# A change to a kernel

A Trainium2 kernel in raw Bass. Each change is traced through the code before it is run; then its result is given, and at the end why.

## The inputs

From the reference program:

~~~python
kernel_name = 'mk_gnn_preln_d2_gnn_r16_192b42'
~~~

The reference program's inputs, by name, type and shape:

~~~text
x: float32 [3125, 256]
src: int32 [100000]
dst: int32 [100000]
edge_attr_64: float32 [100000, 64]
edge_type_16: int32 [100000]
L0_gnn_W1: float32 [320, 256]
L0_gnn_b1: float32 [256]
L0_gnn_W2: float32 [256, 256]
L0_gnn_b2: float32 [256]
L0_gnn_Wg: float32 [320, 256]
L0_gnn_bg: float32 [256]
L0_gnn_gamma: float32 [256]
L0_gnn_beta: float32 [256]
L1_gnn_Wf: float32 [16, 256, 256]
L1_gnn_Wb: float32 [16, 256, 256]
L1_gnn_loop_weight: float32 [256, 256]
L1_gnn_forward_bias: float32 [256]
L1_gnn_backward_bias: float32 [256]
L1_gnn_self_bias: float32 [256]
~~~

## The kernel

This version passes the check below. Parts that the changes do not touch are left out, as marked.

~~~python
import concourse.bass as bass
from concourse import mybir
from contextlib import ExitStack
F32 = mybir.dt.float32
F32R = mybir.dt.float32r
I32 = mybir.dt.int32
ALU = mybir.AluOpType
ACT = mybir.ActivationFunctionType
AX = mybir.AxisListType
RMAX = bass.bass_isa.ReduceOp.max
P = 128
NODES, H, DE, RELS = 3125, 256, 64, 16
EDGES = 100000
NB = -(-NODES // P)
NPAD = NB * P
LAST = NODES - (NB - 1) * P
J = 4
SE = J * P
ST = -(-EDGES // SE)
COLS = ST * J
HK = H // P
AW = H + 2
NQ = RELS
EPS = 1e-5
NW = 11
XA = 10
TS = 4
OB = 6
SI = COLS // 8
# ... lines 30 to 33 left out
RG = 4
RI = P // RG
RR = COLS // RG
RP = ST // RG
GS = 4
QS = 24
# ... lines 40 to 42 left out
def gnn_program(nc, x, dst_l, src_l, typ_l, ea_t, W1, b1, W2, b2, Wg, bg, gamma, beta,
                Wrel, Wl, fbias, bbias, sbias, out):
    ptab = nc.dram_tensor("ptab", (NPAD, 2 * H), F32, kind="Internal").ap()
    proj = [nc.dram_tensor(f"proj{d}", (RELS * NPAD, H), F32, kind="Internal").ap() for d in range(2)]
    sorted1 = nc.dram_tensor("sorted1", (P, COLS), F32, kind="Internal").ap()
    sorted2 = nc.dram_tensor("sorted2", (P, COLS), F32, kind="Internal").ap()
    ctx = ExitStack()
    with ctx:
        def sb(name, shape, dt=F32):
            return ctx.enter_context(nc.sbuf_tensor(name, shape, dt))
        def pb(name, shape):
            return ctx.enter_context(nc.psum_tensor(name, shape, F32))
        def sem(name):
            return ctx.enter_context(nc.semaphore(name))
# ... lines 57 to 66 left out
        w2s = ws[:, 0, :, :].rearrange("p c (k f) -> p c k f", k=HK)
        wbs = ws[:, 1, :, :]
        bias_k = sb("bias_k", [P, 2, H], F32R)
        ones_k = sb("ones_k", [P, P], F32R)
        fbias_b = sb("fbias_b", [P, H])
        some = sb("some", [P, NB])
        brow = sb("brow", [P, 2 * H])
        gamma_b = sb("gamma_b", [P, H])
        beta_b = sb("beta_b", [P, H])
        sbias_b = sb("sbias_b", [P, H])
        ident = sb("ident", [P, P])
        iota = sb("iota", [P, P])
        base = sb("base", [P, NB])
        dst_f = sb("dst_f", [P, COLS])
        src_f = sb("src_f", [P, COLS])
        row_src = sb("row_src", [P, COLS], I32)
        src_t = sb("src_t", [P, COLS], I32)
        key = sb("key", [P, COLS])
        srt = sb("srt", [P, COLS])
        row_dst = sb("row_dst", [P, COLS], I32)
        tops = sb("tops", [P, 8 * S2])
        win = [sb(f"win{k}", [1, ST], I32) for k in range(2)]
        slot = sb("slot", [P, GS, J], I32)
        gslot = sb("gslot", [P, 2 * GS, J], I32)
        onehot = sb("onehot", [P, 3, J, P])
        fa = sb("fa", [P, 10240])
        pbuf = fa[:, 0:4096].rearrange("p (a j f) -> p a j f", a=2, j=J)
        gate = fa[:, 4096:6144].rearrange("p (a j f) -> p a j f", a=2, j=J)
        ea = fa[:, 8192:9216].rearrange("p (a e) -> p a e", a=2)
        dst_i, typ_i = (fa[:, n * COLS:(n + 1) * COLS].bitcast(I32) for n in range(2))
        wbraw = fa[:, 2400:2912]
        tstage = fa[:, 4096:4096 + TS * 512].rearrange("p (a f) -> p a f", a=TS)
        scr = [fa[:, 1568:1568 + COLS], fa[:, 3072:3072 + COLS]]
        w2raw = fa[:, 7232:7744]
        wtop = fa[:, 9216:10240].rearrange("p (k f) -> p k f", k=HK)
        bias_raw = fa[0:2, 6144:6144 + 2 * H].rearrange("p (d f) -> p d f", d=2)
        gbuf = fa[:, 0:GS * J * AW].rearrange("p (a j f) -> p a j f", a=GS, j=J)
        pstage = [fa[:, 4224 + n * 512:4736 + n * 512].rearrange("p (r f) -> p r f", r=2) for n in range(5)]
        wlraw = fa[:, 7232:7744]
        src_blk = fa[:, 7232:7232 + COLS]
        wraw = fa[:, 8192:10240].rearrange("p (a k r f) -> p a k r f", a=2, k=HK, r=2)
        wred = fa[:, 6800:6800 + 2 * ST].rearrange("p (a s) -> p a s", a=2)
        ohf = onehot[:, :, :, :].rearrange("p a j n -> p a (j n)")
        wex = [t.rearrange("p (a s) -> p a s", a=2) for t in (ohf[0:1, 1, 0:2 * ST], fa[0:1, 7624:7624 + 2 * ST])]
        wall = [t.rearrange("p (a s) -> p a s", a=2) for t in (ohf[:, 2, 0:2 * ST], fa[:, 7232:7232 + 2 * ST])]
        hr = sb("hr", [P, 16896], F32R)
        uT = hr[:, 0:4096].rearrange("p (a c k e) -> p a c k e", a=2, c=2, k=HK)
        eas = hr[:, 4096:5120].rearrange("p (a e) -> p a e", a=2)
        msg = hr[:, 5120:9216].rearrange("p (a c j f) -> p a c j f", a=2, c=2, j=J)
        onehot0 = hr[:, 9216:9216 + 3 * SE].rearrange("p (a j n) -> p a j n", a=3, j=J)
        hT = hr[:, 0:12800].rearrange("p (c k n) -> p c k n", c=2, k=HK)
        wsp = hr[:, 12800:16896].rearrange("p (a c k f) -> p a c k f", a=2, c=2, k=HK)
        wtops = hr[:, 12800:14848].rearrange("p (c k f) -> p c k f", c=2, k=HK)
        hTt = hr[:, 14848:15872].rearrange("p (a c k n) -> p a c k n", a=2, c=2, k=HK)
        slot_iota, slot_base = srt[:, 0:P].bitcast(I32), srt[:, P:P + NB].bitcast(I32)
        onehot2 = [t.rearrange("p (a j n) -> p a j n", j=J, n=P) for t in (fa[:, 8192:8192 + GS * SE], fa[:, 4224:4224 + 3 * SE])]
        PARTS = ((1, 0), (0, 1), (0, 0))
        pu = pb("pu", [P, HK, SE])
        pg = pb("pg", [P, J, H])
        pc = pb("pc", [P, J, H])
        pa = pb("pa", [P, 2, SE])
        pslots = [pu[:, 0, :], pu[:, 1, :], pg[:, 0:2, :].rearrange("p j f -> p (j f)"),
                  pg[:, 2:4, :].rearrange("p j f -> p (j f)"), pc[:, 0:2, :].rearrange("p j f -> p (j f)")]
        first_sums = [pu[:, 0, :], pu[:, 1, :], pg[:, 0:2, :].rearrange("p j f -> p (j f)"),
                      pg[:, 2:4, :].rearrange("p j f -> p (j f)")]
        second_sums = [pa[:, 0, :], pa[:, 1, :]]
        further_sums = pc[:, 0:2, :].rearrange("p j f -> p (j f)")
        iota_p = pc[:, 2, 0:P]
        s_memset = sem("s_memset")
        s_x = [sem(f"s_xin{k}") for k in range(2)]
        s_wt = sem("s_wt")
        s_wthi = sem("s_wthi")
# ... lines 139 to 153 left out
        s_eah = sem("s_eah")
        s_eal = sem("s_eal")
        s_ulo = sem("s_ulo")
        s_hhi = sem("s_hhi")
        s_whi = sem("s_whi")
        s_wlo = sem("s_wlo")
        s_h = [sem(f"s_h{k}") for k in range(3)]
        s_tr = [sem(f"s_tr{k}") for k in range(2)]
        s_hT = [sem(f"s_hT{k}") for k in range(2)]
        s_tab = sem("s_tab")
        s_tabc = sem("s_tabc")
        s_tabst = [sem(f"s_tabst{k}") for k in range(TS)]
        s_wmm = [sem(f"s_wmm{k}") for k in range(2)]
        s_wall = [sem(f"s_wall{k}") for k in range(2)]
        s_win = [sem(f"s_win{k}") for k in range(2)]
        s_ready = sem("s_ready")
        s_sort = sem("s_sort")
        s_step = sem("s_step")
        s_out1 = sem("s_out1")
        s_in1 = sem("s_in1")
        s_out2 = sem("s_out2")
        s_plan = sem("s_plan")
        s_rows = sem("s_rows")
        s_gath = [[sem(f"s_gath{k}_{h}") for h in range(GS if k else 2)] for k in range(3)]
        s_back = sem("s_back")
        s_ea = [sem(f"s_ea{k}") for k in range(2)]
        s_u = sem("s_u")
        s_relu = sem("s_relu")
        s_g = sem("s_g")
        s_gsum = sem("s_gsum")
        s_gate = sem("s_gate")
        s_core = sem("s_core")
        s_msg = sem("s_msg")
        s_mhi = sem("s_mhi")
        s_mlo = sem("s_mlo")
        s_oh = [sem(f"s_oh{k}") for k in range(3)]
        s_agg = [sem(f"s_agg{k}") for k in range(3)]
        s_add = [sem(f"s_add{k}") for k in range(3)]
        s_xoh = [sem(f"s_xoh{k}") for k in range(3)]
        s_xadd = [sem(f"s_xadd{k}") for k in range(3)]
        s_soh = sem("s_soh")
        s_sagg = sem("s_sagg")
        s_sadd = sem("s_sadd")
        s_done = [None] + [sem(f"s_done{k}") for k in (1, 2)]
        s_rows2 = sem("s_rows2")
        s_xagg = [sem(f"s_xagg{k}") for k in range(3)]
        s_self = sem("s_self")
        s_selfadd = sem("s_selfadd")
        s_zero = [sem(f"s_zero{k}") for k in range(2)]
        s_wrel = [sem(f"s_wrel{k}") for k in range(2)]
        s_proj = sem("s_proj")
# ... lines 205 to 211 left out
        def past(s, n):
            return not isinstance(s, int) or s >= n
        def evacuate(eng, copy, q, b):
            n = b % 5
            eng.wait_ge(s_proj, NB * q + b + 1)
            if b >= 5:
                eng.wait_ge(s_pst[n], 16 * (5 * q + b // 5))
            elif past(q, 1):
                eng.wait_ge(s_pst[n], 16 * 5 * q)
            copy(pstage[n].rearrange("p r f -> p (r f)"), pslots[n]).then_inc(s_pev[n], 1)
        def supertiles(eng):
            yield 0, 0, 0
            yield 1, 1, 0
            with eng.Fori(0, ST // 2 - 1) as i:
                yield 2 * i + 2, 0, i + 1
                yield 2 * i + 3, 1, i + 1
        def windows_of(eng, k, s, n):
            _, words = nc.values_load_multi_w_load_instructions(
                win[k][0:1, bass.ds(s, n)], engines=(eng.engine,), min_val=0, max_val=(1 << 24) - 1,
                skip_runtime_bounds_check_because="the program packs them")
            return [(bounded(eng, w & 31), bounded(eng, (w >> 5) & 31), (w >> 10) & 0x3FFF) for w in words]
        def bounded(eng, v):
            return eng.snap(nc.s_assert_within(v, 0, NB - 1, skip_runtime_bounds_check_because="they are blocks' numbers"))
        def quads(eng):
            for n in range(GS):
                yield n, n, 0
            with eng.Fori(1, ST // GS) as i:
                for n in range(GS):
                    yield GS * i + n, n, i
        def eights(eng):
            for n in range(GS):
                yield n, n, 0, n
            with eng.Fori(0, ST // (2 * GS)) as i:
                for n in range(2 * GS):
                    yield 2 * GS * i + GS + n, n % GS, 2 * i + 1 + n // GS, (GS + n) % (2 * GS)
        @block.sync
        def _(sp):
            for c, (b0, b1_) in enumerate(((0, XA), (XA, NB - 1))):
                sp.dma_start(res[:, b0:b1_, :], x[b0 * P:b1_ * P, :].rearrange("(b p) f -> p b f", p=P)).then_inc(s_x[c], 16)
            sp.wait_ge(s_xzero, 1)
            sp.dma_start(res[0:LAST, NB - 1, :], x[(NB - 1) * P:NODES, :]).then_inc(s_xlast, 16)
            for t, a in ((gamma_b, gamma), (beta_b, beta), (sbias_b, sbias), (fbias_b, fbias)):
                sp.dma_start(t[:, :], a.to_broadcast([P, H])).then_inc(s_w, 16)
            for b in range(NB):
                sp.wait_ge(s_tabc, b + 1)
                sp.dma_start(ptab[b * P:(b + 1) * P, :], tstage[:, b % TS, :]).then_inc(s_tabst[b % TS], 16)
            sp.wait_ge(s_tab, NB)
            sp.wait_ge(s_ready, 1)
            for s, par, pair in supertiles(sp):
                if past(s, 2):
                    sp.wait_ge(s_eal, s - 1)
                for h in range(2):
                    sp.dma_start(ea[h * DE:(h + 1) * DE, par, :],
                                 ea_t[bass.ds(s, 1), :, :].rearrange("o d e -> (o d) e")).then_inc(s_ea[par], 16)
            wv = Wrel.rearrange("(q r) (k p) f -> q p k r f", r=2, p=P)
            pv = [proj[d].rearrange("(q r b p) f -> q p b r f", r=2, b=NB, p=P) for d in range(2)]
            def load_weights(q, par):
                for kk in range(HK):
                    sp.dma_start(wraw[:, par, kk, :, :],
                                 wv[bass.ds(q, 1), :, kk, :, :].rearrange("q p r f -> (q p) r f")).then_inc(s_wrel[par], 16)
            def store_projections(q, d):
                for b in range(NB):
                    n = b % 5
                    sp.wait_ge(s_pev[n], 5 * q + b // 5 + 1)
                    sp.dma_start(pv[d][bass.ds(q - d * (NQ // 2), 1), :, b, :, :].rearrange("q p r f -> (q p) r f"),
                                 pstage[n]).then_inc(s_pst[n], 16)
            def relations(i, d, last=False):
                for u in range(2):
                    q = 2 * i + u
                    store_projections(q, d)
                    if not last:
                        sp.wait_ge(s_wlo, q + 1)
                        load_weights(q + 2, u)
            sp.wait_ge(s_core, ST)
            load_weights(0, 0)
            load_weights(1, 1)
            sp.wait_ge(s_add[0], ST)
            sp.dma_start(wlraw.rearrange("p (k f) -> p k f", k=HK), Wl.rearrange("(k p) f -> p k f", p=P)).then_inc(s_w2, 16)
            with sp.Fori(0, NQ // 4) as i:
# ... lines 291 to 306 left out
            with sp.Fori(NQ // 4 + 2, NQ // 2 - 1) as i:
                relations(i, 1)
            relations(NQ // 2 - 1, 1, last=True)
            for n in range(5):
                sp.wait_ge(s_pst[n], 16 * 5 * NQ)
# ... lines 312 to 318 left out
        def _(pool):
# ... lines 320 to 325 left out
            def reduce_windows(k):
                pool.wait_ge(s_wmm[k], 1)
                nc.gpsimd.partition_all_reduce(wall[k].rearrange("p a s -> p (a s)"),
                                               wred.rearrange("p a s -> p (a s)"), P, RMAX).then_inc(s_wall[k], 1)
# ... lines 330 to 336 left out
            for s, n, rnd in quads(pool):
# ... lines 338 to 342 left out
                for j in range(J):
                    pool.indirect_dma_start(pbuf[:, n % 2, j, :], None, ptab[:, :],
                                            bass.IndirectOffsetOnAxis(ap=slot[:, n, j:j + 1], axis=0)
                                            ).then_inc(s_gath[0][n % 2], 16)
            pool.wait_ge(s_zero[0], 1)
            for k in (1, 2):
                if k == 2:
                    reduce_windows(1)
                for n in range(5):
                    pool.wait_ge(s_pst[n], 16 * 5 * (NQ // 2) * k)
                for s, n, rnd, at in (eights(pool) if k == 1 else ((s, n, rnd, n) for s, n, rnd in quads(pool))):
                    if past(s, GS):
                        pool.wait_ge(s_done[k], s - GS + 1)
# ... lines 356 to 359 left out
                    for j in range(J):
                        pool.indirect_dma_start(gbuf[:, n, j, 0:H], None, proj[k - 1][:, :],
                                                bass.IndirectOffsetOnAxis(ap=gslot[:, at, j:j + 1], axis=0)
                                                ).then_inc(s_gath[k][n], 16)
        @block.scalar
        def _(act):
            def sqrt_var(k, b0=0, b1_=NB):
                act.wait_ge(s_var[k], 1 + (b0 > 0))
                nc.scalar.activation(rstd[:, b0:b1_], mv[:, b0:b1_, 1], ACT.Sqrt, bias=eps_t[:, 0:1]).then_inc(s_std[k], 1)
            def normalise(k, b, src, func):
                if b == 0:
                    act.wait_ge(s_norm[k], 1)
                elif k == 0 and b == XA:
                    act.wait_ge(s_norm[k], 2)
                nc.scalar.activation(acc[:, b, 0:H], src[:, b, 0:H], func, bias=nmr[:, b:b + 1],
                                     scale=rstd[:, b:b + 1]).then_inc(s_h[k], 1)
# ... lines 376 to 380 left out
                act.dma_start(t[:, :], a).then_inc(s_idx, 16)
            for n, w in enumerate((W1, Wg)):
                for h in range(2):
                    act.dma_start(wbraw[h * DE:(h + 1) * DE, n * H:(n + 1) * H], w[H:H + DE, :]).then_inc(s_w, 16)
            act.dma_start(w2raw.rearrange("p (k f) -> p k f", k=HK), W2.rearrange("(k p) f -> p k f", p=P)).then_inc(s_w, 16)
            for d, bias in enumerate((b2, bbias)):
                act.dma_start(bias_raw[:, d, :], bias.to_broadcast([2, H])).then_inc(s_w, 16)
            def table_high(b):
                act.wait_ge(s_tr[0], b + 1)
                if b >= 2:
                    act.wait_ge(s_tab, b - 1)
                nc.scalar.copy(hTt[:, b % 2, 0, :, :], pa[:, b % 2, 0:H].rearrange("p (k n) -> p k n", k=HK)).then_inc(s_thi, 1)
            act.wait_ge(s_wt, 64)
            nc.scalar.copy(wtops[:, 0, :, :], wtop).then_inc(s_wthi, 1)
            sqrt_var(0, 0, XA)
            normalise(0, 0, res, ACT.Relu)
            normalise(0, 1, res, ACT.Relu)
            for b in range(NB):
                if b == 6:
                    sqrt_var(0, XA, NB)
                if b + 2 < NB:
                    normalise(0, b + 2, res, ACT.Relu)
                table_high(b)
            def features_high(s, par, pair):
                act.wait_ge(s_ea[par], 32 * (pair + 1))
                if past(s, 2):
                    act.wait_ge(s_u, s - 1)
                    act.wait_ge(s_g, s - 1)
                nc.scalar.copy(eas[:, par, :], ea[:, par, :]).then_inc(s_eah, 1)
            def relu_high(s, par):
                act.wait_ge(s_u, s + 1)
                if past(s, 2):
                    act.wait_ge(s_core, s - 1)
                for k in range(HK):
                    last = nc.scalar.activation(uT[:, par, 0, k, :], pu[:, k, :], ACT.Relu)
                last.then_inc(s_relu, 1)
            def gates(s, par):
                act.wait_ge(s_gsum, s + 1)
                nc.scalar.activation(gate[:, par, :, :], gate[:, par, :, :], ACT.Sigmoid).then_inc(s_gate, 1)
            def messages_high(s, par):
                act.wait_ge(s_msg, s + 1)
                if past(s, 2):
                    act.wait_ge(s_add[0], s - 1)
                nc.scalar.copy(msg[:, par, 0, :, :], gate[:, par, :, :]).then_inc(s_mhi, 1)
            def take_plan(s, n):
                nc.scalar.copy(slot[:, n:n + 2, :].rearrange("p a c -> p (a c)"),
                               src_t[:, bass.ds(J * s, 2 * J)]).then_inc(s_plan, 1)
            def l0_quad(r, first=False, last=False):
                for u in range(GS):
                    if u == 0:
# ... lines 431 to 441 left out
            features_high(0, 0, 0)
            l0_quad(0, first=True)
            with act.Fori(1, ST // GS - 1) as r:
                l0_quad(r)
            l0_quad(ST // GS - 1, last=True)
            messages_high(ST - 1, 1)
            sqrt_var(1)
# ... lines 449 to 451 left out
            def transposed_high(b):
                act.wait_ge(s_tr[1], b + 1)
                nc.scalar.copy(hT[:, 0, :, b * P:(b + 1) * P],
                               pa[:, b % 2, 0:H].rearrange("p (k n) -> p k n", k=HK)).then_inc(s_hhi, 1)
# ... lines 456 to 459 left out
            transposed_high(NB - 1)
            def relations(i, next_i, every=False):
                for u in range(2):
                    if next_i is True or u == 0:
                        weights_high(2 * i + u + 1, 1 - u, i + u)
                    for b in range(NB):
                        if every or b % 5 % 2 == 0:
                            evacuate(act, nc.scalar.copy, 2 * i + u, b)
            def weights_high(q, par, half):
                act.wait_ge(s_wrel[par], 16 * HK * (half + 1))
                if past(q, 2):
                    act.wait_ge(s_proj, NB * (q - 1))
                nc.scalar.copy(wsp[:, par, 0, :, :].rearrange("p k f -> p (k f)"),
                               wraw[:, par, :, :, :].rearrange("p k r f -> p (k r f)")).then_inc(s_whi, 1)
            weights_high(0, 0, 0)
            relations(0, True, every=True)
            with act.Fori(1, NQ // 4) as i:
                relations(i, True, every=True)
            with act.Fori(NQ // 4, NQ // 2 - 1) as i:
                relations(i, True)
            relations(NQ // 2 - 1, False)
            def take_rows2(s, n, rnd):
                for h in (n, n + 1):
                    if past(rnd, 1):
                        act.wait_ge(s_gath[2][h], 16 * J * rnd)
                    else:
                        act.wait_ge(s_gath[1][h], 16 * J * (ST // GS))
                nc.scalar.copy(gslot[:, n:n + 2, :].rearrange("p a j -> p (a j)"),
                               row_dst[:, bass.ds(J * s, 2 * J)]).then_inc(s_rows2, 1)
            act.wait_ge(s_wmm[1], 1)
            for n in range(0, GS, 2):
# ... lines 491 to 494 left out
            with act.Fori(1, ST // GS) as i:
                for n in range(0, GS, 2):
                    take_rows2(GS * i + n, n, i)
        @block.tensor
        def _(pe):
            def transposes(k, b):
                pe.wait_ge(s_h[2 * k], b + 1)
                if b >= 2:
                    pe.wait_ge(s_hT[k], b - 1)
                for kk in range(HK):
                    last = nc.tensor.transpose(pa[:, b % 2, kk * P:(kk + 1) * P], acc[:, b, kk * P:(kk + 1) * P], ident[:, :])
                last.then_inc(s_tr[k], 1)
            def table(b):
                pe.wait_ge(s_hT[0], b + 1)
                if b >= 2:
                    pe.wait_ge(s_tabc, b - 1)
                for n, (a, c) in enumerate(PARTS):
                    for kk in range(HK):
                        last = nc.tensor.matmul(pu[:, b % 2, :], hTt[:, b % 2, a, kk, :], wtops[:, c, kk, :],
                                                start=(n == kk == 0), stop=(n == 2 and kk == HK - 1))
                last.then_inc(s_tab, 1)
            def own(b):
                pe.wait_ge(s_hT[1], b + 1)
                if b >= 2:
                    pe.wait_ge(s_selfadd, b - 1)
                for n, (a, c) in enumerate(PARTS):
                    for kk in range(HK):
                        last = nc.tensor.matmul(pu[:, b % 2, 0:H], hT[:, a, kk, b * P:(b + 1) * P], w2s[:, c, kk, :],
                                                start=(n == kk == 0), stop=(n == 2 and kk == HK - 1))
                last.then_inc(s_self, 1)
            pe.wait_ge(s_memset, 1)
            transposes(0, 0)
            pe.wait_ge(s_wtlo, 1)
            for b in range(NB):
                if b + 1 < NB:
                    transposes(0, b + 1)
                table(b)
            pe.wait_ge(s_tabc, NB)
            pe.wait_ge(s_ready, 1)
            def edge_products(s, par, pair):
                pe.wait_ge(s_eal, s + 1)
                if past(s, 1):
                    pe.wait_ge(s_gsum, s)
                for j in range(J):
                    for c in (1, 0):
                        last = nc.tensor.matmul(pg[:, j, :], eas[:, par, j * P:(j + 1) * P], wbs[:, c, H:2 * H],
                                                start=(c == 1), stop=(c == 0))
                last.then_inc(s_g, 1)
                if past(s, 1):
                    pe.wait_ge(s_ulo, s)
                for kk in range(HK):
                    for c in (1, 0):
                        nc.tensor.matmul(pu[:, kk, :], wbs[:, c, kk * P:(kk + 1) * P], eas[:, par, :], start=(c == 1), stop=False)
                pe.wait_ge(s_gath[0][par], 16 * J * (pair + 1))
                for kk in range(HK):
                    for j in range(J):
                        last = nc.tensor.matmul(pu[:, kk, j * P:(j + 1) * P], pbuf[:, par, j, kk * P:(kk + 1) * P],
                                                ident[:, :], is_transpose=True, start=False, stop=(j == J - 1))
                last.then_inc(s_u, 1)
            def core(s, par):
                pe.wait_ge(s_ulo, s + 1)
                if past(s, 1):
                    pe.wait_ge(s_msg, s)
                for jj in range(0, J, 2):
                    nc.tensor.matmul(pc[:, jj:jj + 2, :], ones_k[:, :], bias_k[:, 0:1, :].to_broadcast([P, 2, H]),
                                     start=True, stop=False)
                    for j in (jj, jj + 1):
                        for n, (a, c) in enumerate(PARTS):
                            for kk in range(HK):
                                last = nc.tensor.matmul(pc[:, j, :], uT[:, par, a, kk, j * P:(j + 1) * P], w2s[:, c, kk, :],
                                                        start=False, stop=(j == jj + 1 and n == 2 and kk == HK - 1))
                last.then_inc(s_core, 1)
            def products(k, bank, at, parts, width):
                keys = onehot if k else onehot0
                todo = [(j, rows) for rows in parts for j in range(J)]
                for n, (j, rows) in enumerate(todo):
                    last = nc.tensor.matmul(pa[:, bank, 0:width], keys[:, at, j, :], rows[:, j, :],
                                            start=(n == 0), stop=(n == len(todo) - 1))
                return last
            def sum_edges(k, s, par, rows, arrived, width, w):
                lo, hi, wx = w
                pe.wait_ge(s_oh[k], s + 1)
                pe.wait_ge(*arrived)
                if past(s, 2):
                    pe.wait_ge(s_add[k], s - 1)
                pe.wait_ge(s_xadd[k], wx + lo + 1)
                products(k, par, par, rows, width).then_inc(s_agg[k], 1)
            def sum_further(k, par, rows, width, w):
                lo, hi, wx = w
                with pe.If(hi > lo):
                    with pe.Fori(lo + 1, hi + 1) as b:
                        pe.wait_ge(s_xadd[k], wx + b)
                        pe.wait_ge(s_xoh[k], wx + b)
                        products(k, 1 - par, 2, rows, width).then_inc(s_xagg[k], 1)
            def sum_messages(s, par, w):
                sum_edges(0, s, par, [msg[:, par, c, :, :] for c in (1, 0)], (s_mlo, s + 1), H, w)
            def sum_messages_further(par, w):
                sum_further(0, par, [msg[:, par, c, :, :] for c in (1, 0)], H, w)
            def sum_projections(k, s, n, rnd, w):
                sum_edges(k, s, n % 2, [gbuf[:, n, :, :]], (s_gath[k][n], 16 * J * (rnd + 1)), AW, w)
                sum_further(k, n % 2, [gbuf[:, n, :, :]], AW, w)
            def sum_backward(s, n, rnd, w):
                lo, hi, wx = w
                def products2(out, at):
                    for j in range(J):
                        last = nc.tensor.matmul(out[:, 0:AW], onehot2[at // GS][:, at % GS, j, :], gbuf[:, n, j, :],
                                                start=(j == 0), stop=(j == J - 1))
                    return last
                pe.wait_ge(s_oh[2], s + 1)
                pe.wait_ge(s_gath[2][n], 16 * J * (rnd + 1))
# ... lines 605 to 620 left out
            pe.wait_ge(s_win[0], 1)
            def l0_pair(i, first=False):
                w = ([None] if first else []) + windows_of(pe, 0, 2 * i - 3 + first, 3 - first)
                for u in range(2):
                    edge_products(2 * i + u, u, i)
                    if w[u] is not None:
                        sum_messages_further(1 - u, w[u])
                    core(2 * i - 1 + u, 1 - u)
                    sum_messages(2 * i - 2 + u, u, w[u + 1])
            l0_pair(1, first=True)
            with pe.Fori(2, ST // 2) as i:
                l0_pair(i)
# ... lines 633 to 644 left out
            def project(q, u, b, d):
                n = b % 5
                if b >= 5 or past(q, 1):
                    pe.wait_ge(s_pev[n], 5 * q + b // 5)
                if d:
                    nc.tensor.matmul(pslots[n].rearrange("p (r f) -> p r f", r=2), ones_k[:, :],
                                     bias_k[:, 1:2, :].to_broadcast([P, 2, H]), start=True, stop=False)
                for m, (a, c) in enumerate(PARTS):
                    for kk in range(HK):
                        last = nc.tensor.matmul(pslots[n], hT[:, a, kk, b * P:(b + 1) * P], wsp[:, u, c, kk, :],
                                                start=(not d and m == 0 and kk == 0), stop=(m == 2 and kk == HK - 1))
                last.then_inc(s_proj, 1)
            def forward_relations(i):
                for u in range(2):
                    pe.wait_ge(s_wlo, 2 * i + u + 1)
                    for b in range(NB):
                        project(2 * i + u, u, b, 0)
# ... lines 662 to 684 left out
        def _(dve):
            n_link = [0]
            def link(ins):
                n_link[0] += 1
                ins.then_inc(s_dve, 1)
                dve.wait_ge(s_dve, n_link[0])
            def ln_statistics(k, src, b0=0, b1_=NB):
                for b in range(b0, b1_):
                    last = nc.vector.bn_stats(stats[:, b, :], src[:, b, 0:H])
                link(last)
                for b in range(b0, b1_):
                    last = nc.vector.bn_aggr(mv[:, b, :], stats[:, b, :])
                last.then_inc(s_var[k], 1)
            def ln_scales(k, b0=0, b1_=NB):
                dve.wait_ge(s_std[k], 1 + (b0 > 0))
                link(nc.vector.reciprocal(rstd[:, b0:b1_], rstd[:, b0:b1_]))
                nc.vector.scalar_tensor_tensor(out=nmr[:, b0:b1_], in0=mv[:, b0:b1_, 0], scalar=-1.0, in1=rstd[:, b0:b1_],
                                               op0=ALU.mult, op1=ALU.mult).then_inc(s_norm[k], 1)
            def evacuate_hT(k, b):
                dve.wait_ge(s_tr[k], b + 1)
                pt = pa[:, b % 2, 0:H].rearrange("p (k n) -> p k n", k=HK)
                if k == 0:
                    dve.wait_ge(s_thi, b + 1)
                    nc.vector.tensor_tensor(hTt[:, b % 2, 1, :, :], pt, hTt[:, b % 2, 0, :, :], ALU.subtract).then_inc(s_hT[k], 1)
                else:
                    cols = slice(b * P, (b + 1) * P)
                    dve.wait_ge(s_hhi, b + 1)
                    nc.vector.tensor_tensor(hT[:, 1, :, cols], pt, hT[:, 0, :, cols], ALU.subtract).then_inc(s_hT[k], 1)
            def add_own(b):
                dve.wait_ge(s_self, b + 1)
                last = nc.vector.scalar_tensor_tensor(out=res[:, b, :], in0=pu[:, b % 2, 0:H], scalar=2.0,
                                                      in1=res[:, b, :], op0=ALU.mult, op1=ALU.add)
                last.then_inc(s_selfadd, 1)
            def window_extremes(k, blk):
                v = blk.rearrange("p (s j) -> p s j", j=J)
                nc.vector.tensor_reduce(wred[:, 0, :], v, AX.X, ALU.max)
                link(nc.vector.tensor_reduce(wred[:, 1, :], v, AX.X, ALU.min))
                nc.vector.tensor_scalar(wred[:, 1, :], wred[:, 1, :], -1.0, None, ALU.mult).then_inc(s_wmm[k], 1)
            def windows(k):
# ... lines 724 to 730 left out
                link(nc.vector.tensor_tensor_scan(count, extra, extra, float(NB), ALU.add, ALU.bypass))
                link(nc.vector.tensor_tensor(count, count, extra, ALU.subtract))
                link(nc.vector.scalar_tensor_tensor(out=count, in0=count, scalar=float(-k), in1=first_neg, op0=ALU.add, op1=ALU.add))
                link(nc.vector.scalar_tensor_tensor(out=count, in0=count, scalar=32.0, in1=last, op0=ALU.mult, op1=ALU.add))
                nc.vector.scalar_tensor_tensor(out=win[k][:, :], in0=count, scalar=32.0, in1=first_neg,
                                               op0=ALU.mult, op1=ALU.subtract).then_inc(s_win[k], 1)
            nc.vector.memset(res[:, NB - 1, :], 0.0).then_inc(s_xzero, 1)
            nc.vector.memset(bias_k[:, :, :].bitcast(F32), 0.0)
            link(nc.vector.memset(ones_k[:, :].bitcast(F32), 1.0))
            nc.vector.memset(eps_t[:, :], EPS)
            link(nc.vector.memset(ones_c[:, :], 1.0))
            def split(parts, raw):
                link(nc.vector.tensor_copy(parts[0], raw))
                nc.vector.tensor_tensor(parts[1], raw, parts[0], ALU.subtract)
            def split_row(parts, raw):
                link(nc.vector.tensor_copy(parts, raw))
                link(nc.vector.tensor_tensor(raw, raw, parts, ALU.subtract))
                link(nc.vector.tensor_scalar(parts, parts, ident[0:2, 0:1], None, ALU.mult))
                link(nc.vector.scalar_tensor_tensor(out=parts, in0=raw, scalar=ident[0:2, 1:2], in1=parts,
                                                    op0=ALU.mult, op1=ALU.add))
            def store_table(b):
                dve.wait_ge(s_tab, b + 1)
                if b >= TS:
                    dve.wait_ge(s_tabst[b % TS], 16 * (b // TS))
                nc.vector.tensor_tensor(tstage[:, b % TS, :], pu[:, b % 2, :], brow[:, :], ALU.add).then_inc(s_tabc, 1)
            dst_blk, key_i = row_src[:, :], key[:, :].bitcast(I32)
            def edge_blocks():
                dve.wait_ge(s_memset, 1)
                nc.vector.tensor_copy(base[:, :], slot_base)
                link(nc.vector.tensor_copy(iota[:, :], slot_iota))
                dve.wait_ge(s_idx, 48)
                link(nc.vector.tensor_scalar(dst_blk, dst_i, 7, None, ALU.logical_shift_right))
                nc.vector.tensor_copy(scr[0], dst_blk)
                link(nc.vector.tensor_copy(dst_f[:, :], dst_i))
            def edge_tables():
                nc.vector.tensor_copy(src_f[:, :], src_t[:, :])
                link(nc.vector.tensor_copy(scr[1], typ_i))
                link(nc.vector.tensor_scalar(scr[1], scr[1], float(NPAD), None, ALU.mult))
            def edge_rows():
                nc.vector.tensor_tensor(row_src[:, :], scr[1], src_f[:, :], ALU.add)
                link(nc.vector.tensor_tensor(row_dst[:, :], scr[1], dst_f[:, :], ALU.add))
            def edge_keys():
                link(nc.vector.tensor_scalar(key_i, src_t[:, :], 4096, 16, ALU.bitwise_or, ALU.logical_shift_left))
                link(nc.vector.tensor_tensor(key_i, key_i, row_dst[:, :], ALU.bitwise_or))
            dve.wait_ge(s_x[0], 16)
            ln_statistics(0, res, 0, XA)
            ln_scales(0, 0, XA)
            dve.wait_ge(s_wthi, 1)
            nc.vector.tensor_tensor(wtops[:, 1, :, :], wtop, wtops[:, 0, :, :], ALU.subtract).then_inc(s_wtlo, 1)
            for b in range(NB):
                evacuate_hT(0, b)
                if b >= 1:
                    store_table(b - 1)
                if b == 1:
                    edge_blocks()
                elif b == 2:
                    window_extremes(0, scr[0])
                elif b == 4:
                    dve.wait_ge(s_x[1], 16)
                    dve.wait_ge(s_xlast, 16)
                    ln_statistics(0, res, XA, NB)
                elif b == 6:
                    ln_scales(0, XA, NB)
                elif b == 8:
                    edge_tables()
                elif b == 11:
                    edge_rows()
                elif b == 14:
                    dve.wait_ge(s_w, 16 * NW)
                    split([wbs[:, c, :] for c in range(2)], wbraw)
            store_table(NB - 1)
            nc.vector.memset(ones_c[:, :], 1.0).then_inc(s_ready, 1)
            dve.wait_ge(s_ready, 1)
            def add_gathered(s, par, pair):
                dve.wait_ge(s_g, s + 1)
                dve.wait_ge(s_gath[0][par], 16 * J * (pair + 1))
                if past(s, 2):
                    dve.wait_ge(s_mlo, s - 1)
                nc.vector.tensor_tensor(gate[:, par, :, :], pg[:, :, :], pbuf[:, par, :, H:2 * H], ALU.add).then_inc(s_gsum, 1)
            def features_low(s, par):
                dve.wait_ge(s_eah, s + 1)
                low = slice(DE, 2 * DE)
                nc.vector.tensor_tensor(eas[low, par, :], ea[low, par, :], eas[low, par, :], ALU.subtract).then_inc(s_eal, 1)
            def relu_low(s, par):
                dve.wait_ge(s_relu, s + 1)
                nc.vector.scalar_tensor_tensor(out=uT[:, par, 1, :, :], in0=pu[:, :, :], scalar=0.0, in1=uT[:, par, 0, :, :],
                                               op0=ALU.max, op1=ALU.subtract).then_inc(s_ulo, 1)
            def one_hot(k, s, par, keys, w):
                lo, hi, wx = w
                if past(s, 2):
                    dve.wait_ge(s_agg[k], s - 1)
                compare(k, par, lo, s, keys).then_inc(s_oh[k], 1)
            def compare(k, at, b, s, keys):
                nodes = (iota_p if k else iota[:, :]).unsqueeze(1).to_broadcast([P, J, P])
                own_keys = keys[:, bass.ds(J * s, J)].unsqueeze(2).to_broadcast([P, J, P])
                return nc.vector.scalar_tensor_tensor(out=(onehot0, onehot, onehot2[at // GS])[k][:, at % GS, :, :], in0=nodes, scalar=base[:, bass.ds(b, 1)],
                                                      in1=own_keys, op0=ALU.add, op1=ALU.is_equal)
            def messages(s, par):
                dve.wait_ge(s_core, s + 1)
                dve.wait_ge(s_gate, s + 1)
                nc.vector.tensor_tensor(gate[:, par, :, :], gate[:, par, :, :], pc[:, :, :], ALU.mult).then_inc(s_msg, 1)
            def messages_low(s, par):
                dve.wait_ge(s_mhi, s + 1)
                if past(s, 2):
                    dve.wait_ge(s_add[0], s - 1)
                nc.vector.tensor_tensor(msg[:, par, 1, :, :], gate[:, par, :, :], msg[:, par, 0, :, :],
                                        ALU.subtract).then_inc(s_mlo, 1)
            def add_sums(k, s, par, keys, width, w):
                lo, hi, wx = w
                def add_block(b):
                    dve.wait_ge(s_add[k], s + 1)
                    dve.wait_ge(s_xadd[k], wx + b)
                    dve.wait_ge(s_xagg[k], wx + b)
                    t = acc[:, bass.ds(b, 1), 0:width].rearrange("p o f -> p (o f)")
                    nc.vector.tensor_tensor(t, t, pa[:, 1 - par, 0:width], ALU.add).then_inc(s_xadd[k], 1)
                with dve.If(hi > lo):
# ... lines 847 to 850 left out
                dve.wait_ge(s_agg[k], s + 1)
                t = acc[:, bass.ds(lo, 1), 0:width].rearrange("p o f -> p (o f)")
                nc.vector.tensor_tensor(t, t, pa[:, par, 0:width], ALU.add).then_inc(s_add[k], 1)
                with dve.If(hi > lo):
# ... lines 855 to 860 left out
            def compare2(s, n, w):
                lo, hi, wx = w
                if past(s, GS):
                    dve.wait_ge(s_agg[2], s - GS + 1)
                compare(2, n, lo, s, src_f).then_inc(s_oh[2], 1)
                if past(s, 2):
                    dve.wait_ge(s_sagg, s - 1)
                compare(2, GS + n % 2, bounded(dve, lo + 1), s, src_f).then_inc(s_soh, 1)
            def add2(s, n, w):
                lo, hi, wx = w
                def add(b, sums):
                    t = acc[:, bass.ds(b, 1), :].rearrange("p o f -> p (o f)")
                    return nc.vector.tensor_tensor(t, t, sums[:, 0:AW], ALU.add)
                dve.wait_ge(s_xadd[2], wx + lo + 2)
                if past(s, 1):
# ... lines 876 to 889 left out
            def add_first(s, par, w):
                lo, hi, wx = w
                dve.wait_ge(s_xadd[0], wx + lo + 1)
                if past(s, 1):
                    dve.wait_ge(s_add[0], s)
                dve.wait_ge(s_agg[0], s + 1)
                t = acc[:, bass.ds(lo, 1), 0:H].rearrange("p o f -> p (o f)")
                nc.vector.tensor_tensor(t, t, pa[:, par, 0:H], ALU.add).then_inc(s_add[0], 1)
                with dve.If(hi > lo):
                    compare(0, 2, bounded(dve, lo + 1), s, dst_f).then_inc(s_xoh[0], 1)
            def add_further(s, par, w):
                lo, hi, wx = w
                def add_block(b):
                    dve.wait_ge(s_add[0], s + 1)
                    dve.wait_ge(s_xadd[0], wx + b)
                    dve.wait_ge(s_xagg[0], wx + b)
                    t = acc[:, bass.ds(b, 1), 0:H].rearrange("p o f -> p (o f)")
                    nc.vector.tensor_tensor(t, t, pa[:, 1 - par, 0:H], ALU.add).then_inc(s_xadd[0], 1)
                with dve.If(hi > lo):
# ... lines 909 to 914 left out
            features_low(1, 1)
            split([w2s[:, c, :, :].rearrange("p k f -> p (k f)") for c in range(2)], w2raw)
            split_row(bias_k[0:2, :, :], bias_raw)
            nc.vector.memset(eps_t[:, :], EPS).then_inc(s_split, 1)
# ... lines 919 to 928 left out
            messages_low(0, 0)
            def l0_pair(i, first=False, last=False):
                w = ([None] if first else []) + windows_of(dve, 0, 2 * i - 3 + first, 4 - first)
                for u in range(2):
# ... lines 933 to 941 left out
                    messages_low(2 * i - 1 + u, 1 - u)
            l0_pair(1, first=True)
            with dve.Fori(2, ST // 2 - 1) as i:
                l0_pair(i)
            l0_pair(ST // 2 - 1, last=True)
            w = windows_of(dve, 0, ST - 3, 3)
            add_further(ST - 3, 1, w[0])
# ... lines 949 to 968 left out
            dve.wait_ge(s_w2, 16)
            split([w2s[:, c, :, :].rearrange("p k f -> p (k f)") for c in range(2)], wlraw)
            nc.vector.memset(gbuf[:, :, :, H:AW], 1.0)
            link(nc.vector.memset(ones_c[:, :], 1.0))
# ... lines 973 to 981 left out
            def weights_low(q, par):
                dve.wait_ge(s_whi, q + 1)
                nc.vector.tensor_tensor(wsp[:, par, 1, :, :].rearrange("p k f -> p (k f)"),
                                        wraw[:, par, :, :, :].rearrange("p k r f -> p (k r f)"),
                                        wsp[:, par, 0, :, :].rearrange("p k f -> p (k f)"), ALU.subtract).then_inc(s_wlo, 1)
            def sort_step(before, c):
                if not isinstance(before, int) or before > 0:
                    dve.wait_ge(s_sort, before)
                    dve.sem_inc(s_step, 1)
                top = tops[:, 8 * c:8 * c + 8]
                nc.vector.max(out=top, in_=key[:, :]).then_inc(s_sort, 1)
                dve.wait_ge(s_sort, before + 1)
                dve.sem_inc(s_step, 1)
                nc.vector.match_replace(out=key[:, :], in_to_replace=top, in_values=key[:, :], imm_value=0.0).then_inc(s_sort, 1)
            def keep_sorted(before, it, n):
                if not isinstance(it, int):
                    it = dve.snap(nc.s_assert_within(it, 0, SI - n, skip_runtime_bounds_check_because="the callers see to it"))
                dve.wait_ge(s_sort, before)
                nc.vector.tensor_copy(srt[:, bass.ds(8 * it, 8 * n)], tops[:, 0:8 * n]).then_inc(s_sort, 1)
            def forward_relations(i):
                for u in range(2):
                    weights_low(2 * i + u + 1, 1 - u)
                    before = (2 * S1 + 1) * (2 * i + u)
                    for n in range(S1):
                        sort_step(before + 2 * n, n)
                    keep_sorted(before + 2 * S1, S1 * (2 * i + u), S1)
            def sort_rest():
                rest = SI - S1 * (NQ // 2)
                before = T1 - 2 * rest - 1
                for n in range(rest):
                    sort_step(before + 2 * n, n)
                keep_sorted(before + 2 * rest, SI - rest, rest)
            def sort_region(i, u, half):
                before = T1 + (SI + 2) * i + (2 * S2 + 1) * u
                steps = S2 - u
                if u == half == 0:
                    dve.wait_ge(s_in1, 16 * RG)
                for c in range(2 * half, steps if half == QS // 2 - 1 else 2 * half + 2):
                    sort_step(before + 2 * c, c)
                if half == QS // 2 - 1:
                    keep_sorted(before + 2 * steps, SI // 2 * i + S2 * u, steps)
# ... lines 1023 to 1027 left out
            def take_rows(k, s, n):
                table = row_src[:, :] if k == 1 else row_dst[:, :]
                if not isinstance(s, int):
                    s = dve.snap(nc.s_assert_within(s, 0, ST - 2, skip_runtime_bounds_check_because="an If sees to the last"))
                nc.vector.tensor_copy(gslot[:, n:n + 2, :].rearrange("p a j -> p (a j)"),
                                      table[:, bass.ds(J * s, 2 * J)]).then_inc(s_rows, 1)
            def order_by_source():
                dve.wait_ge(s_back, 16 * RG * (P // RI))
                key_i, blk_i = key[:, :].bitcast(I32), src_blk.bitcast(I32)
                link(nc.vector.tensor_scalar(row_dst[:, :], key_i, 16, 4095, ALU.logical_shift_right, ALU.bitwise_and))
                link(nc.vector.tensor_copy(src_f[:, :], row_dst[:, :]))
                link(nc.vector.tensor_scalar(blk_i, key_i, 23, 31, ALU.logical_shift_right, ALU.bitwise_and))
                link(nc.vector.tensor_copy(src_blk, blk_i))
                link(nc.vector.tensor_scalar(row_dst[:, :], key_i, 65535, None, ALU.bitwise_and))
                window_extremes(1, src_blk)
            def mean(k, done):
                link(nc.vector.tensor_scalar(inv[:, :], acc[:, :, H], 1.0, None, ALU.max))
                link(nc.vector.reciprocal(inv[:, :], inv[:, :]))
                if k == 1:
                    for b in range(NB):
                        last = nc.vector.scalar_tensor_tensor(out=res[:, b, :], in0=fbias_b[:, :], scalar=some[:, b:b + 1],
                                                              in1=res[:, b, :], op0=ALU.mult, op1=ALU.add)
                    link(last)
                for b in range(NB):
                    nc.vector.scalar_tensor_tensor(out=res[:, b, :], in0=acc[:, b, 0:H], scalar=inv[:, b:b + 1],
                                                   in1=res[:, b, :], op0=ALU.mult, op1=ALU.add).then_inc(done, 1)
# ... lines 1054 to 1094 left out
            dve.wait_ge(s_zero[1], NB)
            def backward_quad(i, last=False):
                w = windows_of(dve, 1, GS * i, GS + (0 if last else 2))
                for n in range(GS):
                    if n + 2 < len(w):
                        compare2(GS * i + n + 2, (n + 2) % GS, w[n + 2])
                    add2(GS * i + n, n, w[n])
                return w
# ... lines 1103 to 1113 left out
_INS = ['x', 'dst_l', 'src_l', 'typ_l', 'ea_t', 'W1', 'b1', 'W2', 'b2', 'Wg', 'bg', 'gamma', 'beta',
        'Wrel', 'Wl', 'fbias', 'bbias', 'sbias']
def kernel(**inputs):
# ... lines 1117 to 1119 left out
    def order(a, fill):
        a = np.asarray(a)
        full = np.full((ST * SE,) + a.shape[1:], fill, a.dtype)
        full[:EDGES] = a
        return full.reshape((ST, P, J) + a.shape[1:])
# ... lines 1125 to 1138 left out
    for name in _INS:
        a = np.ascontiguousarray(named[name])
        arrays["in_" + name] = a
        args.append(nc.dram_tensor("in_" + name, a.shape, mybir.dt.from_np(a.dtype), kind="ExternalInput").ap())
    args.append(nc.dram_tensor("out_0", (NODES, H), F32, kind="ExternalOutput").ap())
# ... lines 1144 to 1147 left out
~~~

## The check

Each version is built for the chip and then run in the instruction-level simulator with its race detector on. The run must end, and the outputs must be finite and agree with the reference within bounds. A version can fail by a data race, a semaphore race, a deadlock, NaN or inf, wrong values, a read of memory that it has not written, or a refusal by the build. The simulator fills memory that was never written with NaN and refuses most reads of bytes that still belong to an earlier tile. The race detector takes semaphore waits and drains, with what follows from them, as order. Queue order serves between TensorE's matmuls and transposes, except in the row-tile case below; on another engine it does not order a compute instruction's write after an earlier compute instruction's read, whatever the distance. It also counts as data races, when nothing orders them, two engines on one PSUM bank and 32-partition quadrant, reads included; two matmuls from different row tiles of one tiling mode into one bank and quadrant; and two Pool instructions in which different Q7 cores both read or both write the same 16 partitions, the cores being counted from each operand's start partition. A wait on an engine's compute instruction covers its earlier compute instructions. Most reads of SBUF or PSUM bytes last written under another tensor's name are refused, padding included.

## Change 1, to the kernel above

~~~diff
--- before.py
+++ after.py
@@ -92,7 +92,7 @@
         fa = sb("fa", [P, 10240])
         pbuf = fa[:, 0:4096].rearrange("p (a j f) -> p a j f", a=2, j=J)
         gate = fa[:, 4096:6144].rearrange("p (a j f) -> p a j f", a=2, j=J)
-        ea = fa[:, 8192:9216].rearrange("p (a e) -> p a e", a=2)
+        ea = fa[:, 8192:8192 + 2 * (SE + SE // 2)].rearrange("p (a e) -> p a e", a=2)
         dst_i, typ_i = (fa[:, n * COLS:(n + 1) * COLS].bitcast(I32) for n in range(2))
         wbraw = fa[:, 2400:2912]
         tstage = fa[:, 4096:4096 + TS * 512].rearrange("p (a f) -> p a f", a=TS)
@@ -111,7 +111,7 @@
         wall = [t.rearrange("p (a s) -> p a s", a=2) for t in (ohf[:, 2, 0:2 * ST], fa[:, 7232:7232 + 2 * ST])]
         hr = sb("hr", [P, 16896], F32R)
         uT = hr[:, 0:4096].rearrange("p (a c k e) -> p a c k e", a=2, c=2, k=HK)
-        eas = hr[:, 4096:5120].rearrange("p (a e) -> p a e", a=2)
+        eas = hr[:, 10752:10752 + 2 * (SE + SE // 2)].rearrange("p (a e) -> p a e", a=2)
         msg = hr[:, 5120:9216].rearrange("p (a c j f) -> p a c j f", a=2, c=2, j=J)
         onehot0 = hr[:, 9216:9216 + 3 * SE].rearrange("p (a j n) -> p a j n", a=3, j=J)
         hT = hr[:, 0:12800].rearrange("p (c k n) -> p c k n", c=2, k=HK)
@@ -261,8 +261,12 @@
                 if past(s, 2):
                     sp.wait_ge(s_eal, s - 1)
                 for h in range(2):
-                    sp.dma_start(ea[h * DE:(h + 1) * DE, par, :],
+                    half = slice(h * DE, (h + 1) * DE)
+                    sp.dma_start(ea[half, par, 0:SE],
                                  ea_t[bass.ds(s, 1), :, :].rearrange("o d e -> (o d) e")).then_inc(s_ea[par], 16)
+                    sp.dma_start(ea[half, par, SE:SE + SE // 2],
+                                 ea_t[bass.ds(s, 1), :, h * SE // 2:(h + 1) * SE // 2].rearrange("o d e -> (o d) e")
+                                 ).then_inc(s_ea[par], 16)
             wv = Wrel.rearrange("(q r) (k p) f -> q p k r f", r=2, p=P)
             pv = [proj[d].rearrange("(q r b p) f -> q p b r f", r=2, b=NB, p=P) for d in range(2)]
             def load_weights(q, par):
@@ -402,7 +406,7 @@
                     normalise(0, b + 2, res, ACT.Relu)
                 table_high(b)
             def features_high(s, par, pair):
-                act.wait_ge(s_ea[par], 32 * (pair + 1))
+                act.wait_ge(s_ea[par], 64 * (pair + 1))
                 if past(s, 2):
                     act.wait_ge(s_u, s - 1)
                     act.wait_ge(s_g, s - 1)
@@ -536,15 +540,29 @@
                 if past(s, 1):
                     pe.wait_ge(s_gsum, s)
                 for j in range(J):
-                    for c in (1, 0):
-                        last = nc.tensor.matmul(pg[:, j, :], eas[:, par, j * P:(j + 1) * P], wbs[:, c, H:2 * H],
-                                                start=(c == 1), stop=(c == 0))
-                last.then_inc(s_g, 1)
+                    nc.tensor.matmul(pg[:, j, :], eas[:, par, j * P:(j + 1) * P], wbs[:, 1, H:2 * H],
+                                     start=(j % 2 == 0), stop=False)
+                def low_gate(j):
+                    h, at = j // 2, SE + j % 2 * P
+                    half = slice(h * DE, (h + 1) * DE)
+                    return nc.tensor.matmul(pg[:, j, :], eas[half, par, at:at + P], wbs[half, 0, H:2 * H],
+                                            start=False, stop=(j % 2 == 1))
+                def low_features(kk, h, start):
+                    half = slice(h * DE, (h + 1) * DE)
+                    nc.tensor.matmul(pu[:, kk, h * SE // 2:(h + 1) * SE // 2], wbs[half, 0, kk * P:(kk + 1) * P],
+                                     eas[half, par, SE:SE + SE // 2], start=start, stop=False)
                 if past(s, 1):
                     pe.wait_ge(s_ulo, s)
+                low_gate(0)
+                low_gate(2)
+                low_features(0, 0, True)
+                low_features(1, 1, True)
+                low_gate(1)
+                low_gate(3).then_inc(s_g, 1)
+                low_features(1, 0, False)
+                low_features(0, 1, False)
                 for kk in range(HK):
-                    for c in (1, 0):
-                        nc.tensor.matmul(pu[:, kk, :], wbs[:, c, kk * P:(kk + 1) * P], eas[:, par, :], start=(c == 1), stop=False)
+                    nc.tensor.matmul(pu[:, kk, :], wbs[:, 1, kk * P:(kk + 1) * P], eas[:, par, 0:SE], start=False, stop=False)
                 pe.wait_ge(s_gath[0][par], 16 * J * (pair + 1))
                 for kk in range(HK):
                     for j in range(J):
@@ -797,7 +815,9 @@
                     edge_rows()
                 elif b == 14:
                     dve.wait_ge(s_w, 16 * NW)
-                    split([wbs[:, c, :] for c in range(2)], wbraw)
+                    link(nc.vector.tensor_copy(wbs[:, 0, :], wbraw))
+                    nc.vector.tensor_copy(wbs[0:DE, 1, :], wbraw[0:DE, :])
+                    nc.vector.tensor_tensor(wbs[DE:P, 1, :], wbraw[DE:P, :], wbs[DE:P, 0, :], ALU.subtract)
             store_table(NB - 1)
             nc.vector.memset(ones_c[:, :], 1.0).then_inc(s_ready, 1)
             dve.wait_ge(s_ready, 1)
@@ -809,8 +829,8 @@
                 nc.vector.tensor_tensor(gate[:, par, :, :], pg[:, :, :], pbuf[:, par, :, H:2 * H], ALU.add).then_inc(s_gsum, 1)
             def features_low(s, par):
                 dve.wait_ge(s_eah, s + 1)
-                low = slice(DE, 2 * DE)
-                nc.vector.tensor_tensor(eas[low, par, :], ea[low, par, :], eas[low, par, :], ALU.subtract).then_inc(s_eal, 1)
+                low = slice(SE, SE + SE // 2)
+                nc.vector.tensor_tensor(eas[:, par, low], ea[:, par, low], eas[:, par, low], ALU.subtract).then_inc(s_eal, 1)
             def relu_low(s, par):
                 dve.wait_ge(s_relu, s + 1)
                 nc.vector.scalar_tensor_tensor(out=uT[:, par, 1, :, :], in0=pu[:, :, :], scalar=0.0, in1=uT[:, par, 0, :, :],
~~~

### Trace

1. Hunks, in order.
- `ea` becomes `fa` columns 8192:9728, two parities of 768.
- `eas` moves from `hr` 4096:5120 to 10752:12288, two parities of 768.
- SP issues four DMAs per supertile instead of two: two full 512-column copies and two 256-column halves, on `s_ea[par]`.
- ACT's `features_high` waits for 64 per round.
- PE's `edge_products`: high products over K=128 with `wbs[:, 1]`; low products over K=64 at partitions 0 or 64, into `pg` and `pu`. `s_g` now comes after the `s_ulo` wait.
- DVE's `wbs[:, 1]` becomes the high part on partitions 0:64 and the remainder on 64:128.
- `features_low` subtracts columns 512:768 on all partitions.

2. Space in `fa`. With SE=512 the new `ea` ends at 9728, so parity 1 (8960:9728) overlaps `wtop` at 9216:10240. Is `wtop` still being read when SP loads? SP first passes `sp.wait_ge(s_tab, NB)` and `s_ready`. DVE's read of `wtop` increments `s_wtlo`, after `s_wthi` from ACT's read, and PE waits for `s_wtlo` before any table. Closed by those waits. At the end, `load_weights` refills 8192:10240 only after `s_core` reaches ST=196, which follows all `s_eal` counts. Closed.

3. Space in `hr`. `onehot0` occupies 9216:10752, so `eas` starts exactly after it and ends at 12288, below `wtops` at 12800. `hT` covers columns 0:12800; the new `eas` lies in its c=1 half, 6400:12800, which DVE writes in `evacuate_hT(1, b)`. That write follows `dve.wait_ge(s_tr[1], b + 1)`, a PE increment issued after layer 0, and a wait on an engine's compute instruction covers its earlier compute instructions. Closed.

4. DMA counts. At s=0, four copies give 4·16=64, matching `64 * (pair + 1)` at pair 0. At s=2 the wait is 128; at s=195, pair 97, it is 6272. Can the next round's copies fill a count early? SP waits `s_eal >= s - 1`: for s=2 that is 1, so supertile 0 has been read by ACT (`s_eah`) and by DVE. The round-0 wait of 64 has therefore passed before round 1 adds anything. At s=195 the guard is 194, meaning supertile 193 of the same parity is finished. Closed.

5. Writes of `eas`. `features_high` copies all 768 columns; DVE waits `s_eah >= s + 1` and rewrites only 512:768. PE waits `s_eal >= s + 1`. Reuse at s=2 waits for `s_u` and `s_g` at 1, both from PE on supertile 0; `s_u` increments after every `eas` matmul of that supertile. Every column is written before it is read. In the subtraction both SBUF inputs of the low columns start at partition 0, the same quadrant.

6. Weights. `link(nc.vector.tensor_copy(wbs[:, 0, :], wbraw))` completes before the two new writes. The subtract has both inputs starting at partition 64. The later `s_ready` increment on DVE covers both writes, and PE waits for it. Closed.

7. Arithmetic. High columns hold e_hi in both halves. Against `wbs[:, 1]` they give e_hi·w_hi + e_hi·w_lo. Half h of columns 512:768 holds e_lo for edges h·256 to h·256+255. `low_gate(3)` takes h=1, at=640, which is edges 384:512, as required. `low_features(kk, h)` writes `pu` columns h·256 to h·256+255. The dropped term is e_lo·w_lo, very small. Values are consistent.

8. Accumulation bits. `pg[:, 0:2]` is one 2 KiB bank. j=0 starts and clears it; j=1 has start False on clear bits and overwrites, as the Trainium skill's PSUM page describes. j=2 and j=3 act likewise on the second bank. In `pu`, `low_features(0, 0, True)` clears bank 0 and `(1, 1, True)` clears bank 1; the other halves overwrite, then the K=128 products add. The bit state gives correct sums if the order holds.

9. Does moving `s_g` behind `s_ulo` close a cycle? For s=1, PE needs `relu_low(0)`, which needs `s_relu` and in turn `s_u` of supertile 0, already issued. A cycle exists only if DVE or ACT waits on `s_g` or `s_gsum` for s before doing relu of s-1. The bodies of `l0_pair` and `l0_quad` are left out, so this cannot be settled.

10. Row tiles. K=64 operands starting at partition 0 sit in row tile 0; those at 64 sit in row tile 64, the same tiling mode. The sequence between the K=128 products:
- `low_gate(0)`: tile 0, `pg` bank A
- `low_gate(2)`: tile 64, `pg` bank B
- `low_features(0, 0)`: tile 0, `pu` bank 0
- `low_features(1, 1)`: tile 64, `pu` bank 1
- `low_gate(1)`: tile 0, bank A
- `low_gate(3)`: tile 64, bank B
- `low_features(1, 0)`: tile 0, `pu` bank 1
- `low_features(0, 1)`: tile 64, `pu` bank 0

Do two row tiles ever share a bank? In `pg`, bank A sees only tile 0 and bank B only tile 64: clean.

11. In `pu` they do. Bank 1 is written by tile 64 in `low_features(1, 1, True)` and by tile 0 in `low_features(1, 0, False)`. Bank 0 is written by tile 0, then by tile 64. All outputs span 128 partitions, so all quadrants are shared; disjoint columns do not help. Is there an order? The only intervening instructions are `low_gate(1)` and `low_gate(3)`, both K=64, and `s_g` is incremented but PE waits for nothing between. Queue order is not accepted across row tiles of one tiling mode. The Trainium skill's PSUM page says that two TensorE writes from different row tiles of one tiling mode into one bank × quadrant raise `PSUM_COLLISION` or give silently wrong sums, and leaves the synchronisation to software.

12. Could the matmuls' in-order completion, which the TensorE page reports, serve? It orders ends, not accesses: starts of neighbouring tiles lie about 4 ns apart, so writes may overlap. The two intervening matmuls give distance, not an event. The following K=128 products use every row and are not of this tiling mode, so they add no second instance.

13. Weighing. Loads, layout, reuse and values hold. The possible cycle of step 9 rests on unseen lines. The cross-tile pairs in both `pu` banks occur in the very first `edge_products(0, 0, 0)` on every schedule, with nothing to order them. The forecast is a data race on a PSUM bank; the doubt is whether the spacing in the queue is accepted as order.

Verdict before the run: it fails with a data race (chance of passing: 17 in 100).

### Result

The version failed with a data race.

~~~text
PsumBankConflict: PSUM bank conflict (core 0): PE WRITE(pu) and the earlier PE WRITE(pu) both use PSUM bank 1, partitions 0-31, and nothing orders them: the earlier instruction is PE instruction #208 and engine PE is only synchronized with PE instructions through #200. PSUM collision: two Tensor Engine matmuls from different row tiles (stationary operands at SBUF partitions 64 and 0, tiling mode 64x128) write the same PSUM bank quadrant (partitions 0-127 and 0-127) without ordering. The PE array runs different row tiles of one tiling mode concurrently; on trn2 this is NRT error 1004 (PSUM_COLLISION) at 4 or more fp32 columns per matmul and silently wrong sums at 1-2 columns.
Prior Instruction I-3303 :  PE Matmult out=[dt.float32@pu_set+768:[[1024, 128], [1, 256]]] in=[dt.float32r@hr_set+1092608:[[16896, 64], [1, 256]], dt.float32r@ws_set+132224:[[2048, 64], [1, 128]]] start_tensor_calc=True stop_tensor_calc=False tile_size=(64, 128) tile_position=(64, 0) 
Current Instruction I-3306 :  PE Matmult out=[dt.float32@pu_set+512:[[1024, 128], [1, 256]]] in=[dt.float32r@hr_set+11264:[[16896, 64], [1, 256]], dt.float32r@ws_set+1152:[[2048, 64], [1, 128]]] start_tensor_calc=False stop_tensor_calc=False tile_size=(64, 128) tile_position=(0, 0) 
~~~

## Trying a fix

Step 11 found it. Prior I-3303 is `low_features(1, 1, True)`, row tile 64, PE #208, `pu` columns 256:512 of bank 1; current I-3306 is `low_features(1, 0, False)`, row tile 0, columns 0:256. PE is synchronized only through #200, so PE must wait for `s_g`.

~~~diff
--- before.py
+++ after.py
@@ -560,4 +560,5 @@
                 low_gate(1)
                 low_gate(3).then_inc(s_g, 1)
+                pe.wait_ge(s_g, s + 1)
                 low_features(1, 0, False)
                 low_features(0, 1, False)
~~~

`low_gate(3)` raises `s_g` to s + 1 once per supertile, and a wait on it covers both earlier `low_features` calls, so both `pu` banks are ordered. The next supertile's pair is separated by `s_ulo`. PE waits only on its own issued instruction, so the line adds no cycle. The remaining doubt is the left-out order of DVE and ACT against `s_g` behind `s_ulo`, which would show as a deadlock; it is likely harmless, since the relu of s-1 naturally precedes the gates of s. Chance of passing: 80 in 100.

The patched version passed the check.

The run confirms that waiting for `s_g` orders both `pu` pairs and that no second fault or deadlock follows in the simulator; the patched version was not run on a chip. The patch cures the fault. It also makes `low_features(1, 0, False)` and `low_features(0, 1, False)` wait for both preceding gate products, which those two do not need. So "PE must wait for `s_g`" says too much: a wait on a completion count of `low_features(1, 1, True)` itself would order both pairs as well. The forecast's "likely harmless" was a guess at left-out lines.

## Why change 1 failed

The deciding rule is in the message and on the Trainium skill's PSUM page: different row tiles of one mode may not write one bank and quadrant unsynchronised. Before the change each of these products used all 128 rows, so there was a single row tile and queue order served. The hazard is real on trn2 by that page. Whether these writes overlap on a chip, with two matmuls between them in bank 1 and four in bank 0, was not run.

The trace in hindsight. Step 11 decided it, building on the list in step 10. One phrase in step 11 is false for bank 0: "The only intervening instructions are `low_gate(1)` and `low_gate(3)`". That holds for bank 1. Between `low_features(0, 0, True)` and `low_features(0, 1, False)` stand four: `low_features(1, 1, True)`, the two gates and `low_features(1, 0, False)`. Step 12's "two intervening matmuls" carries the same miscount.

Step 9 rested on the left-out bodies of `l0_pair` and `l0_quad`. The patched version keeps `s_g` behind the `s_ulo` wait and ends in the simulator, so no deadlock arises there. Step 13's doubt is settled: queue spacing does not count as order for the checker.

To carry over. When matmuls are split by rows, as here into K=64 halves at partitions 0 and 64, list the row tile and PSUM bank of each, and look for a completion wait between any two writes from different row tiles of one tiling mode into one bank and quadrant, even at disjoint columns.
